# Cross-attention with LoRA: wider projection matmuls in the batch loop, a re-woven prologue, and a new split of weight-fold work between engines

A Trainium2 kernel in raw Bass, reviewed for correctness before it was run.

## The reference

~~~python
import numpy as np
import jax
import jax.numpy as jnp
def _softmax(x, axis=-1):
    return jax.nn.softmax(x, axis=axis)
def _gelu(x):
    return jax.nn.gelu(x, approximate=True)
def _silu(x):
    return jax.nn.silu(x)
def _sigmoid(x):
    return jax.nn.sigmoid(x)
def _layernorm(x, axis=-1, eps=1e-05):
    m = jnp.mean(x, axis=axis, keepdims=True)
    v = jnp.var(x, axis=axis, keepdims=True)
    return (x - m) / jnp.sqrt(v + eps)
def _scatter_add(tgt, idx, src, axis=0):
    return tgt.at[idx].add(src)
def _segment_sum(src, seg, n):
    return jax.ops.segment_sum(src, seg, n)
kernel_name = 'mk_xattn_seq_d1_seqx_r4_582dd6'
def setup_inputs(seed: int=0):
    np.random.seed(seed)
    _w = jnp.asarray
    def _rec_inputs():
        import jax
        import jax.numpy as jnp
        _rk = jax.random.key(seed)
        x = -0.0003929 + 0.9999 * jax.random.normal(jax.random.fold_in(_rk, 1), (8, 256, 1024), jnp.float32)
        _lenS = 256 - jax.random.randint(jax.random.fold_in(_rk, 7), (8,), 0, max(1, 256 // 4) + 1, jnp.int32)
        _lenS2 = 256 - jax.random.randint(jax.random.fold_in(_rk, 8), (8,), 0, max(1, 256 // 4) + 1, jnp.int32)
        _ctx_4096P = jax.random.normal(jax.random.fold_in(_rk, 11), (8, 16, 1024), jnp.float32)
        _ctx_4096c = jax.random.dirichlet(jax.random.fold_in(_rk, 511), 0.3 * jnp.ones((16,), jnp.float32), (8, 256))
        _ctx_4096t = jnp.einsum('bsk,bkd->bsd', _ctx_4096c, _ctx_4096P)
        _ctx_4096t = _ctx_4096t * jax.lax.rsqrt(jnp.mean(jnp.square(_ctx_4096t)) + 1e-12) * 0.953939
        ctx_4096 = 2.81802e-05 + 1.00001 * (_ctx_4096t + 0.3 * jax.random.normal(jax.random.fold_in(_rk, 611), (8, 256, 1024), jnp.float32))
        return (x, ctx_4096)
    x, ctx_4096 = _rec_inputs()
    def _L0_xattn_setup():
        import jax, jax.numpy as jnp
        import numpy as np
        H = 1024
        NH = 32
        NKV = 8
        HD = H // NH
        R = 16
        SCALING = 32.0 / 16.0
        def _lora_linear(x, W, A, B):
            return x @ W + SCALING * (x @ A @ B)
        key = jax.random.key(seed)
        ks = jax.random.split(key, 16)
        d = {'hidden_states': jax.random.normal(ks[0], (4, 256, H), jnp.float32), 'traces': jax.random.normal(ks[1], (4, 256, H), jnp.float32), 'Wq': jax.random.normal(ks[2], (H, H), jnp.float32) * 0.02, 'Aq': jax.random.normal(ks[3], (H, R), jnp.float32) * 0.02, 'Bq': jax.random.normal(ks[4], (R, H), jnp.float32) * 0.02, 'Wk': jax.random.normal(ks[5], (H, NKV * HD), jnp.float32) * 0.02, 'Ak': jax.random.normal(ks[6], (H, R), jnp.float32) * 0.02, 'Bk': jax.random.normal(ks[7], (R, NKV * HD), jnp.float32) * 0.02, 'Wv': jax.random.normal(ks[8], (H, NKV * HD), jnp.float32) * 0.02, 'Av': jax.random.normal(ks[9], (H, R), jnp.float32) * 0.02, 'Bv': jax.random.normal(ks[10], (R, NKV * HD), jnp.float32) * 0.02, 'Wo': jax.random.normal(ks[11], (H, H), jnp.float32) * 0.02, 'Ao': jax.random.normal(ks[12], (H, R), jnp.float32) * 0.02, 'Bo': jax.random.normal(ks[13], (R, H), jnp.float32) * 0.02}
        return d
    _L0_xattn_all = _L0_xattn_setup()
    _L0_xattn_in = {k: v for k, v in _L0_xattn_all.items() if k in ('Wq', 'Aq', 'Bq', 'Wk', 'Ak', 'Bk', 'Wv', 'Av', 'Bv', 'Wo', 'Ao', 'Bo')}
    del _L0_xattn_all
    return {'x': x, 'ctx_4096': ctx_4096, 'L0_xattn_Wq': _L0_xattn_in['Wq'], 'L0_xattn_Aq': _L0_xattn_in['Aq'], 'L0_xattn_Bq': _L0_xattn_in['Bq'], 'L0_xattn_Wk': _L0_xattn_in['Wk'], 'L0_xattn_Ak': _L0_xattn_in['Ak'], 'L0_xattn_Bk': _L0_xattn_in['Bk'], 'L0_xattn_Wv': _L0_xattn_in['Wv'], 'L0_xattn_Av': _L0_xattn_in['Av'], 'L0_xattn_Bv': _L0_xattn_in['Bv'], 'L0_xattn_Wo': _L0_xattn_in['Wo'], 'L0_xattn_Ao': _L0_xattn_in['Ao'], 'L0_xattn_Bo': _L0_xattn_in['Bo']}
def reference(x, ctx_4096, L0_xattn_Wq, L0_xattn_Aq, L0_xattn_Bq, L0_xattn_Wk, L0_xattn_Ak, L0_xattn_Bk, L0_xattn_Wv, L0_xattn_Av, L0_xattn_Bv, L0_xattn_Wo, L0_xattn_Ao, L0_xattn_Bo):
    import jax
    import jax.numpy as jnp
    def _L0_xattn_ref(hidden_states, traces, Wq, Aq, Bq, Wk, Ak, Bk, Wv, Av, Bv, Wo, Ao, Bo):
        import jax, jax.numpy as jnp
        import numpy as np
        H = 1024
        NH = 32
        NKV = 8
        HD = H // NH
        R = 16
        SCALING = 32.0 / 16.0
        def _lora_linear(x, W, A, B):
            return x @ W + SCALING * (x @ A @ B)
        bsz, q_len, _ = hidden_states.shape
        t_len = traces.shape[1]
        groups = NH // NKV
        q = _lora_linear(hidden_states, Wq, Aq, Bq).reshape(bsz, q_len, NH, HD)
        q = jnp.transpose(q, (0, 2, 1, 3))
        k = _lora_linear(traces, Wk, Ak, Bk).reshape(bsz, t_len, NKV, HD)
        v = _lora_linear(traces, Wv, Av, Bv).reshape(bsz, t_len, NKV, HD)
        k = jnp.transpose(k, (0, 2, 1, 3))
        v = jnp.transpose(v, (0, 2, 1, 3))
        k = jnp.repeat(k, groups, axis=1)
        v = jnp.repeat(v, groups, axis=1)
        scores = jnp.einsum('bhqd,bhtd->bhqt', q, k) / jnp.sqrt(jnp.asarray(HD, q.dtype))
        attn = jax.nn.softmax(scores, axis=-1)
        context = jnp.einsum('bhqt,bhtd->bhqd', attn, v)
        context = jnp.transpose(context, (0, 2, 1, 3)).reshape(bsz, q_len, H)
        out = _lora_linear(context, Wo, Ao, Bo)
        return hidden_states + out
    x = _L0_xattn_ref(x, ctx_4096, L0_xattn_Wq, L0_xattn_Aq, L0_xattn_Bq, L0_xattn_Wk, L0_xattn_Ak, L0_xattn_Bk, L0_xattn_Wv, L0_xattn_Av, L0_xattn_Bv, L0_xattn_Wo, L0_xattn_Ao, L0_xattn_Bo)
    return x
_drawn_inputs = setup_inputs
def setup_inputs(seed=0):
    import zlib
    import numpy as np
    out = dict(_drawn_inputs(seed))
    spreads = {}
    factors = {'L0_xattn_Aq': 8.0, 'L0_xattn_Bq': 8.0, 'L0_xattn_Ak': 8.0, 'L0_xattn_Bk': 8.0}
    for name, (base, spread) in spreads.items():
        noise = np.random.default_rng([zlib.crc32(name.encode()), seed]).standard_normal(out[name].shape)
        drawn = base * np.exp(spread * noise) if base else spread * noise
        out[name] = jnp.asarray(drawn.astype(out[name].dtype))
    for name, factor in factors.items():
        out[name] = (out[name] * factor).astype(out[name].dtype)
    return out
~~~

## The kernel before

This version passed the check below.

Parts that the change does not touch are left out, as marked.

~~~python
from contextlib import ExitStack
import concourse.bass as bass
from concourse import mybir
P = 128
NB = 8
S = 256
D = 1024
KT = D // P
HD = 32
NG = 8
GH = 4
KV = NG * HD
R = 4
LORA_SCALE = 2.0
SCORE_SCALE = float(HD) ** -0.5
SLOTS = 4 * NG
AHEAD = 4
RING = 4
M_ROWS = 8
TURN = 2
LORA_O_SLOTS = (5, 8, 9, 12, 13, 20, 21, 24, 25, 28, 29, 33)
SPLIT_SLOTS = ((3, 7, 8, 11), (3, 8, 12, 16))
LOW_SLOTS = (15, 17, 18, 19)
FIRST_SPLIT = (29, 30, 31, 32)
KM = 3 * HD + M_ROWS
FIRST = 3
GROUP_MM = 3 * KT
FILL = 9
DMA = 16
F32 = mybir.dt.float32
F32R = mybir.dt.float32r
ALU = mybir.AluOpType
ACT = mybir.ActivationFunctionType
AXIS = mybir.AxisListType.X
PROLOGUE = [("k", 0, 0), ("k", 1, 0), ("v", 0, 0), ("q", 0, 0), ("q", 1, 0), ("q", 2, 0),
            ("q", 3, 0), ("v", 1, 0)]
PRO_Q = 3
BODY = [("q", 4, 0), ("q", 5, 0), ("q", 6, 0), ("q", 7, 0), ("k", 0, 1), ("k", 1, 1),
        ("q", 0, 1), ("q", 1, 1), ("q", 2, 1), ("q", 3, 1), ("v", 0, 1), ("v", 1, 1)]
LAST = [g for g in BODY if g[2] == 0]
PRO = len(PROLOGUE)
PER = len(BODY)
SPLITS_PER = sum(g[0] != "v" for g in BODY)
SPLITS_PRO = sum(g[0] != "v" for g in PROLOGUE)
assert PER * GROUP_MM == SLOTS * FILL
FOLD_KV, FOLD_Q, FOLD_O = 0, KT, 3 * KT
FOLDS = 5 * KT
WARM_UP = 32
FOLD_SLOTS = (4, 5, 8, 9, 12, 13, 16, 17) + tuple(range(20, 28))
LAST_FILL = 6
OUT_SLOT = 18
OUT_STEPS = (2, 2, 5, 5, 5, 5, 5, 5, 5, 5, 4, 6, 6, 6, 6, 6, 6, 6, 6)
assert sum(OUT_STEPS) == 4 * GROUP_MM
OUT_ROWS = (24, 29, 33, 37)
EARLY, EARLY_FILL = 6, 7
PRODUCTS = (("A11", "B11", 0), ("S4", "B22", 1), ("S2", "T2", 6), ("A12", "B21", 7), ("S3", "T3", 2),
            ("S1", "T1", 3), ("A22", "T4", 4))
P1, P3, P6, P2, P7, P5, P4 = range(7)
ADDED = ("S1", "S2", "S4", "S3")
T1_SLOTS = (30, 30, 31, 31, 33, 33, 34, 34, 35, 36, 36, 37)
W_RING = 10
KV_ROWS, Q_ROWS = 96, 80
SUM_RING = 4
def xattn(nc, xt, ct, xn, wq, wkv, wo, akv, bkv, aq, bq, a4o, b4o, out):
    with ExitStack() as ctx:
        def sb(name, shape, dt):
            return ctx.enter_context(nc.sbuf_tensor(name, shape, dt))
        def sem(name):
            return ctx.enter_context(nc.semaphore(name))
        w_hl = [sb("w_hi", [P, KT, D], F32R), sb("w_lo", [P, KT, D], F32R)]
        wkv_hl = [sb("wkv_hi", [P, KT, 2 * KV], F32R), sb("wkv_lo", [P, KT, 2 * KV], F32R)]
        x_hl = [sb("x_hi", [P, KT, S], F32R), sb("x_lo", [P, KT, S], F32R)]
        c_hl = [sb("c_hi", [P, KT, S], F32R), sb("c_lo", [P, KT, S], F32R)]
        raw = sb("raw", [P, 4, 2 * S], F32)
        q_stage = sb("q_stage", [P, 2, 2, S], F32R)
        k_stage = sb("k_stage", [P, 2, 2, S], F32R)
        q_stack = sb("q_stack", [P, RING, GH, S], F32R)
        k_stack = sb("k_stack", [P, NG, S], F32R)
        v_new = sb("v_new", [P, 2, KV], F32)
        v_sb = sb("v_sb", [P, 2, KV], F32)
        stage = sb("stage", [P, 2 * D], F32)
        lora_o_sb = sb("lora_o", [P, 2, D], F32R)
# ... lines 83 to 125 left out
        banks = ctx.enter_context(nc.psum_tensor("banks", [P, 8, 512], F32))
# ... lines 127 to 131 left out
        q_dram = nc.dram_tensor("q_parts", [4, 2, P, S], F32, kind="Internal").ap()
        k_dram = nc.dram_tensor("k_parts", [2, 2, P, S], F32, kind="Internal").ap()
        r_dram = nc.dram_tensor("r_rows", [2, GH, S], F32, kind="Internal").ap()
        ctx_dram = nc.dram_tensor("context", [NB, NG, P, S], F32, kind="Internal").ap()
# ... lines 136 to 160 left out
        w_hi_done = sem("w_hi_done")
        w_lo_dve = sem("w_lo_dve")
        w_lo_pool = sem("w_lo_pool")
        c_hi_done = sem("c_hi_done")
        c_ready = sem("c_ready")
        x_hi_done = sem("x_hi_done")
        x_ready = sem("x_ready")
        proj_mm = sem("proj_mm")
        proj_hi = sem("proj_hi")
        proj_out = sem("proj_out")
        scores_mm = sem("scores_mm")
        max_done = sem("max_done")
        exp_done = sem("exp_done")
        max_hi = sem("max_hi")
        max_split = sem("max_split")
        max_turned = sem("max_turned")
        max_placed = sem("max_placed")
        consts_zero = sem("consts_zero")
        consts_ready = sem("consts_ready")
# ... lines 180 to 204 left out
        def split_number(i, n):
            return n * SPLITS_PER + (SPLITS_PRO + sum(g[0] != "v" for g in BODY[:i]))
        def end_slot(i, last=False):
            return FIRST + (GROUP_MM * (i + 1) - 1) // (LAST_FILL if last else FILL)
        def fold_tile(f):
# ... lines 210 to 212 left out
            return w_raw[f % W_RING] if f < FOLD_O else w_raw_o[f % 4 + 4 * (f >= FOLD_O + KT)]
        def lora_o_ready(engine):
            engine.wait_ge(lora_ready, 1)
            engine.wait_ge(lora_b_ready, 2)
        def w_landed(f):
            if f < FOLD_O:
                return w_in[f % W_RING], DMA * (f // W_RING + 1)
            return wo_in[f % 4], DMA * ((f - FOLD_O) // 4 + 1)
        def pe_adds(f):
            return f < FOLD_Q or f % 4 == 0 and f < FOLD_O
        def sums_to(f):
            return sum(not pe_adds(i) for i in range(f + 1))
        def adds_to(f):
            return sum(pe_adds(i) for i in range(f + 1))
        def sum_of(f):
            return w_sum[:, (sums_to(f) - 1) % SUM_RING, :]
        def lows_done(engine, f):
            engine.wait_ge(w_lo_dve, adds_to(f))
            if sums_to(f):
                engine.wait_ge(w_lo_pool, sums_to(f))
        def fold_bank(f):
            return banks[:, f % 4, :] if f < FOLD_O else proj_bank[f - FOLD_O not in (2, 3, 6, 7)]
        def w_piece(f, part):
            if f < FOLD_Q:
                return wkv_hl[part][:, f, :]
# ... lines 238 to 240 left out
            return w_hl[part][:, kt, 512 * half:512 * (half + 1)]
        def wo_piece(part, kt, half):
            return w_hl[part][:, kt, 512:1024] if half else wkv_hl[part][:, kt, :]
        def fold_chunks(s):
# ... lines 245 to 264 left out
        def added(name):
            return added_room[name].rearrange("p (a h n) -> p a h n", a=2, h=2)
        def form(p, part):
            return form_room[p][:, 512 * part:512 * (part + 1)].rearrange("p (a h n) -> p a h n", a=2, h=2)
        def row_quarter(rows, i, l):
            return rows[i - 1][:, 512 * (l - 1):512 * l]
        def need(engine, semaphore, value):
            if not isinstance(value, int) or value > 0:
                engine.wait_ge(semaphore, value)
        @block.sync
        def _(sp):
            def wait(semaphore, value):
                sp.wait_ge(semaphore, value)
                if not isinstance(value, int):
                    sp.sem_inc(sp_waits, 1)
            def load_inputs(src, b, j):
                sp.dma_start(raw[:, j, :], src[b, :, 2 * S * j:2 * S * (j + 1)]).then_inc(raw_in[j], DMA)
# ... lines 282 to 294 left out
            def stack_q(g, fills_of_stage, st_before):
# ... lines 296 to 298 left out
                for r, part in enumerate((0, 1, 0)):
                    sp.dma_start(q_stack[HD * r:HD * (r + 1), g % RING].bitcast(F32),
                                 q_dram[g % 4, part].rearrange("(c p) n -> p c n", c=GH)).then_inc(q_stacked[g % RING], DMA)
            def load_ctx(v, i):
                parts = ctx_dram[v].rearrange("(a h) p n -> h p a n", h=2)
                for h in range(2):
                    sp.dma_start(ctx_raw[i][:, :, S * h:S * (h + 1)], parts[h]).then_inc(ctx_in[i], DMA)
            def send_q(g, count):
                wait(proj_out, count)
                sp.dma_start(q_dram[g % 4].rearrange("h p n -> p h n"),
                             q_stage[:, g % 2].bitcast(F32)).then_inc(q_stored[g % 2], DMA)
            def send_k(m, count):
                wait(proj_out, count)
                sp.dma_start(k_dram[m].rearrange("h p n -> p h n"),
                             k_stage[:, m].bitcast(F32)).then_inc(k_stored[m], DMA)
            def stack_k(m, fills, st_before):
                wait(k_stored[m], fills * DMA)
                if not isinstance(st_before, int) or st_before > 0:
                    wait(st_mm, st_before)
                for r, part in enumerate((0, 0, 1)):
                    sp.dma_start(k_stack[HD * r:HD * (r + 1), 4 * m:4 * m + 4].bitcast(F32),
                                 k_dram[m, part].rearrange("(c p) n -> p c n", c=4)).then_inc(k_stacked[m], DMA)
            def load_stack(n, a, b):
                for i in range(2):
# ... lines 323 to 339 left out
            for f in range(FOLD_Q + KT + 2, FOLD_O):
                load_w(f)
            def load_context(b, *chunks):
                for j in chunks:
                    wait(x_ready, (b - 1) * 4 + (j + 1))
                    if b < NB:
                        load_inputs(ct, b, j)
                    else:
                        sp.dma_start(raw[:, j, :].rearrange("p (g n) -> p g n", g=2),
                                     ctx_dram[0, 2 * j:2 * j + 2].rearrange("g p n -> p g n")
                                     ).then_inc(raw_in[j], DMA)
            load_context(1, 0, 1, 2, 3)
            stack_k(0, 1, 0)
            for g in range(4):
                send_q(g, g + PRO_Q + 1)
                if g < 2:
                    stack_q(g, 1, 0)
                elif g == 2:
                    stack_q(2, 2, 0)
                    wait(stack_lo_pool, 4)
                    wait(fold_mm, FOLD_Q + KT + 3)
                    wait(w_summed, sums_to(FOLD_Q + KT + 3))
                    sp.dma_start(stage[:, 0:D], a4o).then_inc(lora_in[2], DMA)
                    sp.dma_start(stage[:, D:2 * D], b4o).then_inc(lora_in[2], DMA)
            for i in range(2):
                sp.sem_inc(ctx_stored[i], DMA)
                sp.sem_inc(r_spread[i], DMA)
            def body(b, first, last):
                unit0 = b * NG
                group0 = b * PER + PRO
# ... lines 370 to 558 left out
        def _(pool):
# ... lines 560 to 610 left out
            def place_max(b, u, hp):
# ... lines 612 to 614 left out
                nc.gpsimd.tensor_tensor(q_stack[rows, u % RING, heads],
                                        turned_sb[rows, u % 2].unsqueeze(1).broadcast_to([M_ROWS, 2, S]),
                                        head_mask[rows, heads].unsqueeze(2).broadcast_to([M_ROWS, 2, S]),
                                        ALU.mult).then_inc(max_placed, 1)
                pool.wait_ge(max_placed, b * (2 * NG) + (2 * u + hp + 1))
            def slot(b, s, first, last):
                u, c = divmod(s, 4)
                if s == 14 and not last:
                    pool.wait_ge(proj_mm, b * PER + (PRO + BODY.index(("q", 7, 0)) + 1))
                    next_high(b, 0)
                if c == TURN and u >= 0 and not (last and u >= NG):
# ... lines 626 to 631 left out
                if s in SPLIT_SLOTS[last]:
                    j = SPLIT_SLOTS[last].index(s)
                    if j == 0:
                        pool.wait_ge(proj_mm, b * PER + PRO)
                    input_split(c_hl, j, b * 2 + 3, c_hi_done, b * 4 + (j + 5), c_ready)
                if s == 5:
                    pool.wait_ge(proj_out, b * PER + PRO)
                    need(pool, ctx_mm, b * NG)
                    nc.gpsimd.tensor_tensor(v_sb[:], v_new[:], ones[:, 0:2].unsqueeze(2).broadcast_to([P, 2, KV]), ALU.mult).then_inc(v_moved, 1)
                    pool.wait_ge(v_moved, b + 1)
                if 14 < s < 18 and not last:
                    next_high(b, s - 14)
# ... lines 644 to 660 left out
            def add_rows(v):
                def add(i, l, what):
                    x = row_quarter(x_rows, i, l)
                    nc.gpsimd.tensor_tensor(x, x, what, ALU.add).then_inc(rows_added, 1)
                pool.wait_ge(copied, v - 1)
                pool.wait_ge(rows_in[0], (v + 1) * DMA)
# ... lines 667 to 680 left out
        def _(act):
            def high(parts, j, done, fills):
                act.wait_ge(raw_in[j], fills * DMA)
                nc.scalar.activation(parts[0][:, 2 * j:2 * j + 2, :].rearrange("p a b -> p (a b)"),
                                     raw[:, j, :], ACT.Copy).then_inc(done, 1)
            def w_high(f):
# ... lines 687 to 690 left out
                else:
                    act.wait_ge(w_summed, sums_to(f))
                    nc.scalar.activation(w_piece(f, 0), sum_of(f), ACT.Copy).then_inc(w_hi_done, 1)
            def proj_high(kind, i, bank, group_id, stored):
                act.wait_ge(proj_mm, group_id + 1)
                if kind == "q":
                    if stored is not None:
                        act.wait_ge(q_stored[i % 2], stored)
                    nc.scalar.activation(q_stage[:, i % 2, 0, :], proj_bank[bank][:, 0:S],
                                         ACT.Copy).then_inc(proj_hi, 1)
                else:
                    if stored is not None:
                        act.wait_ge(k_stored[i], stored)
                    nc.scalar.activation(k_stage[:, i, 0, :], proj_bank[bank][:, 0:S],
                                         ACT.Copy, scale=-SCORE_SCALE).then_inc(proj_hi, 1)
            def exps(b, s):
                u, c = divmod(s, 4)
# ... lines 708 to 726 left out
                nc.scalar.activation(stack_b[n], b_raw[n], ACT.Copy).then_inc(stack_hi_act, 1)
                nc.scalar.activation(stack_a[n][:, 512:], a_raw[n][1], ACT.Copy).then_inc(stack_hi_act, 1)
            def build_stack_o():
                act.wait_ge(lora_in[2], DMA * 2)
                nc.scalar.activation(lora_o[0][:, 512:], stage[:, 512:D], ACT.Copy).then_inc(lora_hi_act, 1)
            def w_highs(*folds):
                for f in folds:
                    w_high(FOLD_Q + f)
            def early_q_high(g):
                proj_high("q", g, (g + PRO_Q) % 2, g + PRO_Q, DMA if g >= 2 else None)
            build_stack(0)
            for f in range(FOLD_Q):
                w_high(f)
                if 2 <= f < 6:
                    high(c_hl, f - 2, c_hi_done, 1)
            build_stack(1)
            proj_high("k", 0, 0, 0, None)
            for j in range(4):
                high(x_hl, j, x_hi_done, 2)
            proj_high("k", 1, 1, 1, None)
            w_highs(*range(8))
            w_highs(8, 9, 10)
            early_q_high(0)
            w_highs(11, 12, 13)
            early_q_high(1)
            w_highs(14, 15)
            early_q_high(2)
            def proj_highs(b, s, last):
                for i, (kind, gi, nxt) in enumerate(LAST if last else BODY):
                    if end_slot(i, last) + 1 == s and kind != "v":
                        fills = b * 4 + (4 * nxt + gi // 2) if kind == "q" else b + 1
                        proj_high(kind, gi, i % 2, b * PER + (PRO + i), fills * DMA)
            def slot(b, s, first, last):
                u, c = divmod(s, 4)
                if last:
# ... lines 762 to 785 left out
            for s in range(FIRST, SLOTS + 4):
                slot(NB - 1, s, False, True)
            def t_high(name, raw_tile, steps):
                act.wait_ge(t_step, steps)
                nc.scalar.activation(wo_forms[name][0], raw_tile, ACT.Copy).then_inc(t_hi, 1)
            def form_high(v, p):
# ... lines 792 to 828 left out
        def _(dve):
            def build_stack(n):
# ... lines 831 to 834 left out
                nc.vector.tensor_tensor(stack_a[n][rows, 0:512], a_raw[n][0][rows], stack_a[n][rows, 0:512],
                                        ALU.subtract).then_inc(stack_lo_dve, 1)
            def build_stack_o(step):
                o_a, o_b, a_dst, b_dst = stage[:, 0:D], stage[:, D:2 * D], *lora_o
                if step == 0:
                    dve.wait_ge(lora_in[2], DMA * 2)
                if step < 6:
                    raw_part, part, i = ((o_b, b_dst, step) if step < 4 else (o_a, a_dst, step - 4))
                    cols = slice(256 * i, 256 * (i + 1))
                    nc.vector.tensor_copy(part[:, cols], raw_part[:, cols]).then_inc(lora_o_part, 1)
                else:
                    kind, i = divmod(step - 6, 2)
# ... lines 847 to 851 left out
                    nc.vector.tensor_tensor(part[rows, cols], raw_part[rows, cols], part[rows, cols], ALU.subtract
                                            ).then_inc((lora_ready if kind == 2 else lora_b_ready) if i else lora_o_part, 1)
            def w_total(f):
                dve.wait_ge(fold_mm, f + 1)
                dve.wait_ge(*w_landed(f))
                if sums_to(f) > SUM_RING:
                    dve.wait_ge(w_lo_pool, sums_to(f) - SUM_RING)
                nc.vector.scalar_tensor_tensor(
                    out=sum_of(f), in0=fold_bank(f), scalar=LORA_SCALE, in1=w_raw_of(f),
                    op0=ALU.mult, op1=ALU.add).then_inc(w_summed, 1)
            def w_low(f):
                dve.wait_ge(w_hi_done, f + 1)
                nc.vector.scalar_tensor_tensor(
                    out=w_piece(f, 1), in0=fold_bank(f), scalar=LORA_SCALE, in1=w_piece(f, 0),
                    op0=ALU.mult, op1=ALU.subtract).then_inc(w_lo_dve, 1)
            def proj_low(kind, i, bank, group_id, splits, moves):
                src = proj_bank[bank][:, 0:S]
                if kind == "v":
                    dve.wait_ge(proj_mm, group_id + 1)
                    need(dve, v_moved, moves)
                    nc.vector.tensor_copy(v_new[:, i, :], src).then_inc(proj_out, 1)
                elif kind == "k":
                    dve.wait_ge(proj_hi, splits)
                    nc.vector.scalar_tensor_tensor(
                        out=k_stage[:, i, 1, :], in0=src, scalar=-SCORE_SCALE, in1=k_stage[:, i, 0, :],
                        op0=ALU.mult, op1=ALU.subtract).then_inc(proj_out, 1)
                else:
                    dve.wait_ge(proj_hi, splits)
                    nc.vector.tensor_tensor(q_stage[:, i % 2, 1, :], src, q_stage[:, i % 2, 0, :],
                                            ALU.subtract).then_inc(proj_out, 1)
            def row_max(b, s):
                u, c = divmod(s, 4)
                dve.wait_ge(scores_mm, b * SLOTS + (s + 1))
                nc.vector.tensor_reduce(out=neg_max[:, u % 2, 2 * c:2 * c + 2],
                                        in_=score_bank[c % 2].rearrange("p (h t) -> p h t", h=2),
                                        axis=AXIS, op=ALU.min).then_inc(max_done, 1)
            def split_max(b, u):
                both = neg_max[:, u % 2, :].rearrange("p (a h) -> p a h", a=2)
                hi, lo = (max_parts[:, :, 3 * HD + GH * i:3 * HD + GH * (i + 1)] for i in range(2))
                dve.wait_ge(max_done, b * SLOTS + (4 * u + 4))
                need(dve, max_turned, b * NG + u)
                nc.vector.tensor_copy(hi.bitcast(F32R), both).then_inc(max_hi, 1)
                dve.wait_ge(max_hi, b * NG + (u + 1))
                nc.vector.tensor_tensor(lo, both, hi, ALU.subtract).then_inc(max_split, 1)
            def reciprocal(b, u):
                dve.wait_ge(exp_done, b * SLOTS + (4 * u + 4))
# ... lines 898 to 905 left out
            def normalize(b, u):
# ... lines 907 to 909 left out
                nc.vector.tensor_tensor(ctx_stage[:, u % 2, :], ctx_bank, scales[:, u % 2, :],
                                        ALU.mult).then_inc(ctx_done, 1)
            def input_low(parts, j, hi_done, ready, count):
                cols = [t[:, 2 * j:2 * j + 2, :].rearrange("p a b -> p (a b)") for t in parts]
                dve.wait_ge(hi_done, count)
                nc.vector.tensor_tensor(cols[1], raw[:, j, :], cols[0], ALU.subtract).then_inc(ready, 1)
            def w_pairs(*pairs):
                for f in pairs:
                    if not pe_adds(f):
                        w_total(f)
                    w_total(f + 1)
                    if pe_adds(f):
                        w_low(f)
            def early_q_low(g):
                proj_low("q", g, (g + PRO_Q) % 2, g + PRO_Q, 3 + g, None)
            build_stack(0)
            for f in range(FOLD_Q):
                w_low(f)
                if 2 <= f < 6:
                    input_low(c_hl, f - 2, c_hi_done, c_ready, f - 1)
            build_stack(1)
            proj_low("k", 0, 0, 0, 1, None)
            for j in range(4):
                input_low(x_hl, j, x_hi_done, x_ready, j + 1)
            proj_low("k", 1, 1, 1, 2, None)
            w_pairs(*range(FOLD_Q, FOLD_Q + KT, 2))
            proj_low("v", 0, 0, PRO_Q - 1, None, 0)
            w_pairs(FOLD_Q + 8, FOLD_Q + 10)
            early_q_low(0)
            w_pairs(FOLD_Q + 12)
            early_q_low(1)
            w_pairs(FOLD_Q + 14)
            early_q_low(2)
            dve.wait_ge(consts_ready, 4)
            def proj_lows(b, s, last):
                for i, (kind, gi, nxt) in enumerate(LAST if last else BODY):
                    if end_slot(i, last) + 1 == s:
                        proj_low(kind, gi, i % 2, b * PER + (PRO + i),
                                 split_number(i + 1, b) if kind != "v" and not last else
                                 b * SPLITS_PER + (SPLITS_PRO + i + 1),
                                 b + 1)
            def first_rows(j):
# ... lines 952 to 955 left out
                nc.vector.tensor_tensor(x_rows[qh][:, cols], first_out_bank(j), x_rows[qh][:, cols],
                                        ALU.add).then_inc(o_out, 1)
            def first_low(j):
                hi, lo = (t[:, 2 * j:2 * j + 2, :].rearrange("p a b -> p (a b)") for t in o_parts[1])
                dve.wait_ge(first_hi, j + 1)
                nc.vector.tensor_tensor(lo, ctx_raw[1][:, j, :], hi, ALU.subtract).then_inc(o_ready, 1)
            def t1_piece(n):
                op, kt = divmod(n, 4)
                if op == 0:
                    if kt == 0:
                        dve.wait_ge(w_lo_pool, sums_to(FOLDS - 1))
                    nc.vector.tensor_tensor(t3_raw[:, kt, :], wo_forms["B12"][0][:, kt, :].bitcast(F32),
                                            wo_forms["B12"][1][:, kt, :].bitcast(F32), ALU.add).then_inc(t_step, 1)
                elif op == 1:
                    if kt == 0:
                        dve.wait_ge(ctx_mm, (NB - 1) * NG + 7)
                    dve.wait_ge(t_step, n - 3)
                    nc.vector.tensor_tensor(t1_raw[:, kt, :], t3_raw[:, kt, :],
                                            wo_forms["B11"][0][:, kt, :].bitcast(F32), ALU.subtract).then_inc(t_step, 1)
                else:
                    dve.wait_ge(t_step, n - 3)
                    nc.vector.tensor_tensor(t1_raw[:, kt, :], t1_raw[:, kt, :],
                                            wo_forms["B11"][1][:, kt, :].bitcast(F32), ALU.subtract).then_inc(t_step, 1)
            def t_sum(place, one, two, how, steps):
                dve.wait_ge(t_step, steps)
                nc.vector.tensor_tensor(place, one, two, how).then_inc(t_step, 1)
            def add_form(name, one, two, how):
                nc.vector.tensor_tensor(added(name), one, two, how).then_inc(form_added, 1)
            def t_low(name, raw_tile, highs):
                dve.wait_ge(t_hi, highs)
                nc.vector.tensor_tensor(wo_forms[name][1], raw_tile, wo_forms[name][0], ALU.subtract).then_inc(t_lo, 1)
            def form_low(v, p):
                dve.wait_ge(form_hi, products_to(v, p))
                nc.vector.tensor_tensor(form(p, 1), form_source(v, p), form(p, 0), ALU.subtract).then_inc(form_lo, 1)
            def slot(b, s, first, last):
                u, c = divmod(s, 4)
# ... lines 992 to 1007 left out
                    reciprocal(b, u)
                if c == 3 and not (first and u < 2):
                    normalize(b, u - 2)
                if last:
                    if s - 1 in FIRST_SPLIT:
                        first_low(FIRST_SPLIT.index(s - 1))
                    for n in range(len(T1_SLOTS)):
                        if T1_SLOTS[n] == s:
                            t1_piece(n)
                if first and s == 0:
                    proj_low("q", 3, EARLY % 2, EARLY, 6, None)
                if s < FIRST:
                    return
                if s == FIRST:
                    proj_low("v", 1, 1, b * PER + (PRO - 1), None, b)
                if first and s in LORA_O_SLOTS:
                    build_stack_o(LORA_O_SLOTS.index(s))
                if not last:
                    proj_lows(b, s, last)
                    if s in LOW_SLOTS:
                        j = LOW_SLOTS.index(s)
                        input_low(x_hl, j, x_hi_done, x_ready, b * 4 + (j + 5))
            for s in range(-AHEAD, FIRST + SLOTS):
                slot(0, s, True, False)
# ... lines 1032 to 1038 left out
            def plain_rows(n):
# ... lines 1040 to 1045 left out
                nc.vector.tensor_tensor(out_rows[h][:, cols], out_bank(n), x_rows[h][:, cols],
                                        ALU.add).then_inc(o_out, 1)
            def put_out(v, p, i, l, added):
                if (i, l) in ((1, 1), (2, 2)):
                    dve.wait_ge(out_stored[i - 1], (v + 1) * DMA)
                dve.wait_ge(rows_added, 4 * (v - 2) + added)
                nc.vector.tensor_tensor(row_quarter(out_rows, i, l), product_bank(p),
                                        row_quarter(x_rows, i, l), ALU.add).then_inc(o_out, 1)
            def take_product(v, p):
                dve.wait_ge(product_mm, products_to(v, p))
                if p == P3:
                    x = row_quarter(x_rows, 1, 2)
                    dve.wait_ge(rows_in[0], (v + 1) * DMA)
                    nc.vector.tensor_tensor(x, product_bank(P3), x, ALU.add).then_inc(p3_added, 1)
                if p == P6:
                    dve.wait_ge(copied, v - 1)
                    need(dve, rows_added, 4 * (v - 3) + 2)
                    nc.vector.tensor_tensor(u2, product_bank(P6), p1_copy[:], ALU.add).then_inc(u_done, 1)
                if p == P2:
                    put_out(v, P2, 1, 1, 1)
                if p == P7:
                    dve.wait_ge(u_done, 2 * (v - 2) + 1)
                    need(dve, rows_added, 4 * (v - 2))
                    nc.vector.tensor_tensor(u3, product_bank(P7), u2, ALU.add).then_inc(u_done, 1)
                if p == P5:
                    put_out(v, P5, 2, 2, 3)
# ... lines 1072 to 1113 left out
        def _(pe):
            def fold_mms(f):
                before = f - (4 if f < FOLD_O else 1)
                if before >= (0 if f < FOLD_O else FOLD_O):
# ... lines 1118 to 1125 left out
                    a, b = stack_a[0][:, P * f:P * (f + 1)], stack_b[0]
                else:
                    kt, half = fold_tile(f)
                    a, b = (stack_a[1], stack_b[1]) if f < FOLD_O else lora_o
                    a, b = a[:, P * kt:P * (kt + 1)], b[:, 512 * half:512 * (half + 1)]
                if pe_adds(f):
                    nc.tensor.matmul(bank, half_ident[:], w_raw_of(f), start=True, stop=False)
                last = nc.tensor.matmul(bank, a, b, start=not pe_adds(f), stop=True)
                last.then_inc(fold_mm, 1)
            def group_step(kind, i, bank, k):
                kt, product = divmod(k, 3)
                w_part, t_part = ((0, 0), (0, 1), (1, 0))[product]
                if kind == "q":
                    lhs, rhs = w_hl[w_part][:, kt, P * i:P * (i + 1)], x_hl[t_part][:, kt, :]
                elif kind == "k":
                    lhs, rhs = wkv_hl[w_part][:, kt, P * i:P * (i + 1)], c_hl[t_part][:, kt, :]
                else:
                    lhs, rhs = c_hl[t_part][:, kt, P * i:P * (i + 1)], wkv_hl[w_part][:, kt, KV:2 * KV]
                mm = nc.tensor.matmul(proj_bank[bank][:, 0:S], lhs, rhs, start=(k == 0),
                                      stop=(k == GROUP_MM - 1))
                if k == GROUP_MM - 1:
                    mm.then_inc(proj_mm, 1)
            def inputs_ready(kind, i, k, batches):
                if i == 0 and kind in "qk" and k % 6 == 0:
                    pe.wait_ge(x_ready if kind == "q" else c_ready, batches * 4 + (k // 6 + 1))
            def scores(b, s):
                u, c = divmod(s, 4)
                qh, hp = divmod(c, 2)
                if c == 0:
# ... lines 1155 to 1183 left out
            def context(b, u):
                need(pe, ctx_done, b * NG + u)
                pe.wait_ge(st_exp, b * SLOTS + (4 * u + 4))
                if u == 0:
                    pe.wait_ge(v_moved, b + 1)
                for t in range(2):
                    for h in range(GH):
# ... lines 1191 to 1195 left out
                last.then_inc(ctx_mm, 1)
            def out_step(i, bank, qh, half, k):
                kt, product = divmod(k, 3)
                w_part, t_part = ((0, 0), (0, 1), (1, 0))[product]
# ... lines 1200 to 1203 left out
                if k == GROUP_MM - 1:
                    mm.then_inc(o_mm, 1)
            pe.wait_ge(ident_ready, 1)
            with pe.Fori(0, WARM_UP // 8) as _:
# ... lines 1208 to 1215 left out
                fold_mms(f)
            def early_step(n):
                j, k = divmod(n, GROUP_MM)
                kind, i, _ = PROLOGUE[j]
                if k == 0 and j >= 2:
                    pe.wait_ge(proj_out, j - 1)
                inputs_ready(kind, i, k, 0)
                if j == 0 and k % 3 == 0:
                    lows_done(pe, k // 3)
                if j == PRO_Q and k % 3 == 0:
                    lows_done(pe, FOLD_Q + k // 3)
                group_step(kind, i, j % 2, k)
            for n in range(2 * GROUP_MM):
                early_step(n)
            pe.wait_ge(stack_lo_dve, 2)
            pe.wait_ge(stack_lo_pool, 3)
            for kt in range(KT):
                if kt == 4:
                    pe.wait_ge(stack_lo_pool, 4)
                fold_mms(FOLD_Q + kt)
                for n in range(3):
                    early_step(2 * GROUP_MM + 3 * kt + n)
            for kt in range(KT):
                fold_mms(FOLD_Q + KT + kt)
                for n in range(9):
                    early_step(3 * GROUP_MM + 9 * kt + n)
            pe.wait_ge(consts_ready, 4)
            def slot(b, s, first, last):
                u, c = divmod(s, 4)
                if last:
                    for f in fold_chunks(s):
                        if f == FOLD_O:
                            lora_o_ready(pe)
                        if f - FOLD_O in (0, 2, 4, 6, 8):
                            pe.wait_ge(proj_out, b * PER + (PRO + (f - FOLD_O) // 2))
                        fold_mms(f)
                if c == TURN and u >= 0 and not (last and u > NG):
# ... lines 1253 to 1262 left out
                for k in todo:
# ... lines 1264 to 1267 left out
                    if step == 0:
                        pe.wait_ge(proj_out, EARLY + j - 1 if s < FIRST else
                                   b * PER + (PRO + j - 1))
                        if last and j >= 1:
                            pe.wait_ge(w_summed, sums_to(FOLD_O + 2 * j - 1))
                    if first and s >= FIRST and k == 0:
                        lows_done(pe, FOLD_O - 1)
                    if nx:
                        inputs_ready(kind, i, step, b + 1)
                    group_step(kind, i, j % 2, step)
                if last:
                    for step in out_group(s):
                        j, k = divmod(step, GROUP_MM)
                        half, qh = divmod(j, 2)
                        if step == 0:
                            pe.wait_ge(c_ready, 4 * NB + 4)
                            pe.wait_ge(w_summed, sums_to(FOLD_O + KT - 1))
                        if k == 0 and j == 1:
                            pe.wait_ge(o_out, 1)
# ... lines 1287 to 1310 left out
            def product(v, p):
# ... lines 1312 to 1322 left out
                for k in range(12):
                    kt, part = divmod(k, 3)
                    w_part, a_part = ((0, 0), (0, 1), (1, 0))[part]
                    mm = nc.tensor.matmul(product_bank(p), form_room[p][:, 512 * a_part + P * kt:512 * a_part + P * (kt + 1)],
                                          wo_forms[weight][w_part][:, kt, :],
                                          start=(k == 0), stop=(k == 11))
                mm.then_inc(product_mm, 1)
            for v in range(2, NB):
                for p in range(7):
                    product(v, p)
def kernel(**inputs):
# ... lines 1334 to 1372 left out
    args = [nc.dram_tensor(n, a.shape, mybir.dt.from_np(a.dtype), kind="ExternalInput").ap()
            for n, a in arrays.items()]
    out = nc.dram_tensor("out", (NB, S, D), F32, kind="ExternalOutput").ap()
# ... lines 1376 to 1379 left out
~~~

## The change

The hi and lo halves of the inputs and of the K/V weights move into shared tensors. One 512-column matmul then computes the hi-by-hi and hi-by-lo products of a projection together, leaving two matmuls per K tile instead of three. The vector engine adds the second half of the bank while it forms the low parts. The prologue is re-ordered so that the first Q group and the first V group are woven among the weight folds, with more folds adding their base weight on the tensor engine and fewer on the vector engine.

~~~diff
--- before.py
+++ after.py
@@ -31,11 +31,12 @@
 F32R = mybir.dt.float32r
 ALU = mybir.AluOpType
 ACT = mybir.ActivationFunctionType
 AXIS = mybir.AxisListType.X
-PROLOGUE = [("k", 0, 0), ("k", 1, 0), ("v", 0, 0), ("q", 0, 0), ("q", 1, 0), ("q", 2, 0),
+PROLOGUE = [("k", 0, 0), ("k", 1, 0), ("q", 0, 0), ("v", 0, 0), ("q", 1, 0), ("q", 2, 0),
             ("q", 3, 0), ("v", 1, 0)]
-PRO_Q = 3
+PRO_V = 3
+PRO_Q = (2, 4, 5, 6)
 BODY = [("q", 4, 0), ("q", 5, 0), ("q", 6, 0), ("q", 7, 0), ("k", 0, 1), ("k", 1, 1),
         ("q", 0, 1), ("q", 1, 1), ("q", 2, 1), ("q", 3, 1), ("v", 0, 1), ("v", 1, 1)]
 LAST = [g for g in BODY if g[2] == 0]
 PRO = len(PROLOGUE)
@@ -57,8 +58,10 @@
             ("S1", "T1", 3), ("A22", "T4", 4))
 P1, P3, P6, P2, P7, P5, P4 = range(7)
 ADDED = ("S1", "S2", "S4", "S3")
 T1_SLOTS = (30, 30, 31, 31, 33, 33, 34, 34, 35, 36, 36, 37)
+WEAVE = (((),) + ((("v", 3),),) * 3 + ((("q", 3),),) * 3 + ((("q", 6),),)
+         + ((("q", 9),), (("v", 9),), (("v", 6), ("n", 3)), (("n", 9),), (("n", 9),), (("n", 9),), (("n", 9),), (("n", 9),)))
 W_RING = 10
 KV_ROWS, Q_ROWS = 96, 80
 SUM_RING = 4
 def xattn(nc, xt, ct, xn, wq, wkv, wo, akv, bkv, aq, bq, a4o, b4o, out):
@@ -67,11 +70,12 @@
             return ctx.enter_context(nc.sbuf_tensor(name, shape, dt))
         def sem(name):
             return ctx.enter_context(nc.semaphore(name))
         w_hl = [sb("w_hi", [P, KT, D], F32R), sb("w_lo", [P, KT, D], F32R)]
-        wkv_hl = [sb("wkv_hi", [P, KT, 2 * KV], F32R), sb("wkv_lo", [P, KT, 2 * KV], F32R)]
-        x_hl = [sb("x_hi", [P, KT, S], F32R), sb("x_lo", [P, KT, S], F32R)]
-        c_hl = [sb("c_hi", [P, KT, S], F32R), sb("c_lo", [P, KT, S], F32R)]
+        wkv_both = sb("wkv_both", [P, 2, KT, 2 * KV], F32R)
+        x_both = sb("x_both", [P, 2, KT, S], F32R)
+        c_both = sb("c_both", [P, 2, KT, S], F32R)
+        wkv_hl, x_hl, c_hl = ([t[:, i] for i in range(2)] for t in (wkv_both, x_both, c_both))
         raw = sb("raw", [P, 4, 2 * S], F32)
         q_stage = sb("q_stage", [P, 2, 2, S], F32R)
         k_stage = sb("k_stage", [P, 2, 2, S], F32R)
         q_stack = sb("q_stack", [P, RING, GH, S], F32R)
@@ -166,8 +170,9 @@
         x_hi_done = sem("x_hi_done")
         x_ready = sem("x_ready")
         proj_mm = sem("proj_mm")
         proj_hi = sem("proj_hi")
+        proj_part = sem("proj_part")
         proj_out = sem("proj_out")
         scores_mm = sem("scores_mm")
         max_done = sem("max_done")
         exp_done = sem("exp_done")
@@ -218,9 +223,9 @@
             if f < FOLD_O:
                 return w_in[f % W_RING], DMA * (f // W_RING + 1)
             return wo_in[f % 4], DMA * ((f - FOLD_O) // 4 + 1)
         def pe_adds(f):
-            return f < FOLD_Q or f % 4 == 0 and f < FOLD_O
+            return f < FOLD_Q or f in (FOLD_Q + 1, FOLD_Q + 3, FOLD_Q + 5, FOLD_Q + 7, FOLD_Q + 8, FOLD_Q + 12)
         def sums_to(f):
             return sum(not pe_adds(i) for i in range(f + 1))
         def adds_to(f):
             return sum(pe_adds(i) for i in range(f + 1))
@@ -347,12 +352,12 @@
                     else:
                         sp.dma_start(raw[:, j, :].rearrange("p (g n) -> p g n", g=2),
                                      ctx_dram[0, 2 * j:2 * j + 2].rearrange("g p n -> p g n")
                                      ).then_inc(raw_in[j], DMA)
-            load_context(1, 0, 1, 2, 3)
             stack_k(0, 1, 0)
             for g in range(4):
-                send_q(g, g + PRO_Q + 1)
+                send_q(g, PRO_Q[g] + 1)
+                load_context(1, g)
                 if g < 2:
                     stack_q(g, 1, 0)
                 elif g == 2:
                     stack_q(2, 2, 0)
@@ -732,23 +737,23 @@
             def w_highs(*folds):
                 for f in folds:
                     w_high(FOLD_Q + f)
             def early_q_high(g):
-                proj_high("q", g, (g + PRO_Q) % 2, g + PRO_Q, DMA if g >= 2 else None)
+                proj_high("q", g, PRO_Q[g] % 2, PRO_Q[g], DMA if g >= 2 else None)
             build_stack(0)
             for f in range(FOLD_Q):
                 w_high(f)
                 if 2 <= f < 6:
                     high(c_hl, f - 2, c_hi_done, 1)
             build_stack(1)
             proj_high("k", 0, 0, 0, None)
-            for j in range(4):
+            for j in range(3):
                 high(x_hl, j, x_hi_done, 2)
             proj_high("k", 1, 1, 1, None)
-            w_highs(*range(8))
-            w_highs(8, 9, 10)
+            high(x_hl, 3, x_hi_done, 2)
+            w_highs(*range(9))
             early_q_high(0)
-            w_highs(11, 12, 13)
+            w_highs(9, 10, 11, 12, 13)
             early_q_high(1)
             w_highs(14, 15)
             early_q_high(2)
             def proj_highs(b, s, last):
@@ -863,9 +868,9 @@
                 dve.wait_ge(w_hi_done, f + 1)
                 nc.vector.scalar_tensor_tensor(
                     out=w_piece(f, 1), in0=fold_bank(f), scalar=LORA_SCALE, in1=w_piece(f, 0),
                     op0=ALU.mult, op1=ALU.subtract).then_inc(w_lo_dve, 1)
-            def proj_low(kind, i, bank, group_id, splits, moves):
+            def narrow_low(kind, i, bank, group_id, splits, moves):
                 src = proj_bank[bank][:, 0:S]
                 if kind == "v":
                     dve.wait_ge(proj_mm, group_id + 1)
                     need(dve, v_moved, moves)
@@ -878,8 +883,30 @@
                 else:
                     dve.wait_ge(proj_hi, splits)
                     nc.vector.tensor_tensor(q_stage[:, i % 2, 1, :], src, q_stage[:, i % 2, 0, :],
                                             ALU.subtract).then_inc(proj_out, 1)
+            def proj_low(kind, i, bank, group_id, splits, moves):
+                main, minor = (proj_bank[bank][:, S * n:S * (n + 1)] for n in range(2))
+                if kind == "v":
+                    dve.wait_ge(proj_mm, group_id + 1)
+                    need(dve, v_moved, moves)
+                    nc.vector.tensor_copy(v_new[:, i, :], main).then_inc(proj_part, 1)
+                    dve.wait_ge(proj_part, group_id + 1)
+                    nc.vector.tensor_tensor(v_new[:, i, :], minor, v_new[:, i, :], ALU.add).then_inc(proj_out, 1)
+                elif kind == "k":
+                    hi, lo = (k_stage[:, i, n, :] for n in range(2))
+                    dve.wait_ge(proj_hi, splits)
+                    nc.vector.scalar_tensor_tensor(out=lo, in0=main, scalar=-SCORE_SCALE, in1=hi,
+                                                   op0=ALU.mult, op1=ALU.subtract).then_inc(proj_part, 1)
+                    dve.wait_ge(proj_part, group_id + 1)
+                    nc.vector.scalar_tensor_tensor(out=lo, in0=minor, scalar=-SCORE_SCALE, in1=lo,
+                                                   op0=ALU.mult, op1=ALU.add).then_inc(proj_out, 1)
+                else:
+                    hi, lo = (q_stage[:, i % 2, n, :] for n in range(2))
+                    dve.wait_ge(proj_hi, splits)
+                    nc.vector.tensor_tensor(lo, main, hi, ALU.subtract).then_inc(proj_part, 1)
+                    dve.wait_ge(proj_part, group_id + 1)
+                    nc.vector.tensor_tensor(lo, minor, lo, ALU.add).then_inc(proj_out, 1)
             def row_max(b, s):
                 u, c = divmod(s, 4)
                 dve.wait_ge(scores_mm, b * SLOTS + (s + 1))
                 nc.vector.tensor_reduce(out=neg_max[:, u % 2, 2 * c:2 * c + 2],
@@ -920,23 +947,37 @@
                     w_total(f + 1)
                     if pe_adds(f):
                         w_low(f)
             def early_q_low(g):
-                proj_low("q", g, (g + PRO_Q) % 2, g + PRO_Q, 3 + g, None)
+                narrow_low("q", g, PRO_Q[g] % 2, PRO_Q[g], 3 + g, None)
+            dve.sem_inc(proj_part, PRO)
             build_stack(0)
             for f in range(FOLD_Q):
                 w_low(f)
                 if 2 <= f < 6:
                     input_low(c_hl, f - 2, c_hi_done, c_ready, f - 1)
             build_stack(1)
-            proj_low("k", 0, 0, 0, 1, None)
-            for j in range(4):
+            narrow_low("k", 0, 0, 0, 1, None)
+            def x_low(j):
                 input_low(x_hl, j, x_hi_done, x_ready, j + 1)
-            proj_low("k", 1, 1, 1, 2, None)
-            w_pairs(*range(FOLD_Q, FOLD_Q + KT, 2))
-            proj_low("v", 0, 0, PRO_Q - 1, None, 0)
-            w_pairs(FOLD_Q + 8, FOLD_Q + 10)
+            x_low(0)
+            x_low(1)
+            narrow_low("k", 1, 1, 1, 2, None)
+            w_total(FOLD_Q)
+            w_total(FOLD_Q + 2)
+            x_low(2)
+            w_low(FOLD_Q + 1)
+            w_total(FOLD_Q + 4)
+            x_low(3)
+            w_low(FOLD_Q + 3)
+            w_total(FOLD_Q + 6)
+            w_low(FOLD_Q + 5)
+            w_low(FOLD_Q + 7)
+            w_low(FOLD_Q + 8)
             early_q_low(0)
+            w_total(FOLD_Q + 9)
+            w_pairs(FOLD_Q + 10)
+            narrow_low("v", 0, PRO_V % 2, PRO_V, None, 0)
             w_pairs(FOLD_Q + 12)
             early_q_low(1)
             w_pairs(FOLD_Q + 14)
             early_q_low(2)
@@ -1013,14 +1054,14 @@
                         first_low(FIRST_SPLIT.index(s - 1))
                     for n in range(len(T1_SLOTS)):
                         if T1_SLOTS[n] == s:
                             t1_piece(n)
-                if first and s == 0:
-                    proj_low("q", 3, EARLY % 2, EARLY, 6, None)
+                if first and s == 1:
+                    narrow_low("q", 3, EARLY % 2, EARLY, 6, None)
                 if s < FIRST:
                     return
                 if s == FIRST:
-                    proj_low("v", 1, 1, b * PER + (PRO - 1), None, b)
+                    (narrow_low if first else proj_low)("v", 1, 1, b * PER + (PRO - 1), None, b)
                 if first and s in LORA_O_SLOTS:
                     build_stack_o(LORA_O_SLOTS.index(s))
                 if not last:
                     proj_lows(b, s, last)
@@ -1131,19 +1172,38 @@
                 if pe_adds(f):
                     nc.tensor.matmul(bank, half_ident[:], w_raw_of(f), start=True, stop=False)
                 last = nc.tensor.matmul(bank, a, b, start=not pe_adds(f), stop=True)
                 last.then_inc(fold_mm, 1)
-            def group_step(kind, i, bank, k):
+            def narrow_step(kind, i, bank, k):
                 kt, product = divmod(k, 3)
                 w_part, t_part = ((0, 0), (0, 1), (1, 0))[product]
                 if kind == "q":
-                    lhs, rhs = w_hl[w_part][:, kt, P * i:P * (i + 1)], x_hl[t_part][:, kt, :]
+                    still, moving = w_hl[w_part][:, kt, P * i:P * (i + 1)], x_hl[t_part][:, kt, :]
                 elif kind == "k":
-                    lhs, rhs = wkv_hl[w_part][:, kt, P * i:P * (i + 1)], c_hl[t_part][:, kt, :]
+                    still, moving = wkv_hl[w_part][:, kt, P * i:P * (i + 1)], c_hl[t_part][:, kt, :]
                 else:
-                    lhs, rhs = c_hl[t_part][:, kt, P * i:P * (i + 1)], wkv_hl[w_part][:, kt, KV:2 * KV]
-                mm = nc.tensor.matmul(proj_bank[bank][:, 0:S], lhs, rhs, start=(k == 0),
-                                      stop=(k == GROUP_MM - 1))
+                    still, moving = c_hl[t_part][:, kt, P * i:P * (i + 1)], wkv_hl[w_part][:, kt, KV:2 * KV]
+                mm = nc.tensor.matmul(proj_bank[bank][:, 0:S], still, moving, start=(k == 0), stop=(k == GROUP_MM - 1))
+                if k == GROUP_MM - 1:
+                    mm.then_inc(proj_mm, 1)
+            def group_step(kind, i, bank, k):
+                kt, piece = divmod(k, 3)
+                narrow, wide = (0, 2) if kt == KT - 1 else (2, 0)
+                if piece not in (narrow, wide):
+                    return
+                part = int(piece == narrow)
+                if kind == "q":
+                    still, moving = w_hl[part][:, kt, P * i:P * (i + 1)], x_both
+                elif kind == "k":
+                    still, moving = wkv_hl[part][:, kt, P * i:P * (i + 1)], c_both
+                else:
+                    still, moving = c_hl[part][:, kt, P * i:P * (i + 1)], wkv_both
+                cols = slice(KV, 2 * KV) if kind == "v" else slice(0, S)
+                if piece == narrow:
+                    mm = nc.tensor.matmul(proj_bank[bank][:, 0:S], still, moving[:, 0, kt, cols], start=False, stop=False)
+                else:
+                    mm = nc.tensor.matmul(proj_bank[bank].rearrange("p (a n) -> p a n", a=2), still, moving[:, :, kt, cols],
+                                          start=(k == 0), stop=(k == GROUP_MM - 1))
                 if k == GROUP_MM - 1:
                     mm.then_inc(proj_mm, 1)
             def inputs_ready(kind, i, k, batches):
                 if i == 0 and kind in "qk" and k % 6 == 0:
@@ -1221,25 +1281,24 @@
                     pe.wait_ge(proj_out, j - 1)
                 inputs_ready(kind, i, k, 0)
                 if j == 0 and k % 3 == 0:
                     lows_done(pe, k // 3)
-                if j == PRO_Q and k % 3 == 0:
+                if j == PRO_Q[0] and k % 3 == 0:
                     lows_done(pe, FOLD_Q + k // 3)
-                group_step(kind, i, j % 2, k)
+                narrow_step(kind, i, j % 2, k)
             for n in range(2 * GROUP_MM):
                 early_step(n)
             pe.wait_ge(stack_lo_dve, 2)
             pe.wait_ge(stack_lo_pool, 3)
-            for kt in range(KT):
-                if kt == 4:
+            starts = {"q": PRO_Q[0] * GROUP_MM, "v": PRO_V * GROUP_MM, "n": PRO_Q[1] * GROUP_MM}
+            for n, pieces in enumerate(WEAVE):
+                if n == 4:
                     pe.wait_ge(stack_lo_pool, 4)
-                fold_mms(FOLD_Q + kt)
-                for n in range(3):
-                    early_step(2 * GROUP_MM + 3 * kt + n)
-            for kt in range(KT):
-                fold_mms(FOLD_Q + KT + kt)
-                for n in range(9):
-                    early_step(3 * GROUP_MM + 9 * kt + n)
+                fold_mms(FOLD_Q + n)
+                for group, steps in pieces:
+                    for _ in range(steps):
+                        early_step(starts[group])
+                        starts[group] += 1
             pe.wait_ge(consts_ready, 4)
             def slot(b, s, first, last):
                 u, c = divmod(s, 4)
                 if last:
@@ -1273,9 +1332,9 @@
                     if first and s >= FIRST and k == 0:
                         lows_done(pe, FOLD_O - 1)
                     if nx:
                         inputs_ready(kind, i, step, b + 1)
-                    group_step(kind, i, j % 2, step)
+                    (narrow_step if s < FIRST else group_step)(kind, i, j % 2, step)
                 if last:
                     for step in out_group(s):
                         j, k = divmod(step, GROUP_MM)
                         half, qh = divmod(j, 2)
~~~

## The check

The check is the build for the chip, then a run in the instruction-level simulator with its race detector on. The run must end, and the outputs must be finite and agree with the reference within bounds. The ways it can end:

A. it passes
B. a data race: two accesses to the same memory (SBUF, PSUM or DRAM) that nothing orders, a PSUM bank conflict among them
C. a semaphore race: a wait that different increments can meet, or an increment or clear that is not ordered with a wait and can change what the wait sees
D. deadlock or hang: instructions wait on each other for ever, whether the build finds the cycle, the simulator stops, or the run times out
E. NaN or inf turns up in an output or on the way
F. wrong values: finite, but they differ from the reference by more than the check allows
G. a read of memory that was never written or still holds another tile's data, or an access out of bounds
H. the build refuses the kernel: no space, an operand or instruction that the hardware rules do not allow, or a check of the builder such as low-precision accumulation
I. the chip stops the program with an error

## The review, before the run

**Wide groups.** In `group_step`, tiles 0 to 6 run wide at piece 0 and narrow at piece 2. Tile 7 runs narrow first and wide last.
- Step 0 is therefore a 512-column `start=True`, and step 23 is a 512-column `stop=True` that carries `proj_mm`.
- Wide uses the hi stationary part against `moving[:, :, kt, cols]`, giving hi·hi in columns 0–255 and hi·lo in 256–511. Narrow adds lo·hi to the first half, where bits are already set.
- The three products match `narrow_step`. The output is 512 fp32, exactly one bank.

**Readers of the bank.** ACT copies the main half and DVE waits on `proj_hi`. DVE writes `lo`, waits on `proj_part`, then adds `minor`.
- Only the second operation increments `proj_out`, so PE cannot reuse the bank before both reads finish.
- Each DVE operation has one PSUM input.
- K scales both halves by `-SCORE_SCALE`. V waits on `v_moved` before its first write.

**`proj_part` counts.** It starts at `PRO` = 8, and the first wide group has id 8 and waits for 9.
- The twelve groups of a batch follow in id order. `("v",1,1)` is taken at the next `s == FIRST` with id b·12+7.
- The last batch starts from 92, and its first group waits for 93.
- DVE is the only incrementer and the only waiter.

**Narrow against wide pairing.** PE uses `narrow_step` for `s < FIRST`, which is only groups 6 and 7. DVE uses `narrow_low` for q3 and, when `first`, for v1. They agree.

**`WEAVE`.** It has 16 entries: q 9+6+9 = 24, v 9+9+6 = 24, n 3+45 = 48.
- Completion order is k0, k1, q0 (n=8), v0 (n=10), q1 (n=13), q2 (n=15), matching ids 0–5 and the DVE order of `proj_out`.
- Bank reuse waits `proj_out >= j-1`: q0 ≥1, v0 ≥2, q1 ≥3, q2 ≥4. q0 and v0 are open together but in banks 0 and 1.

**Folds.** With F = `FOLD_Q`, sums are F+0,2,4,6,9,10,11,13,14,15 and adds are F+1,3,5,7,8,12.
- DVE issues both lists in ascending order, so `sums_to` and `adds_to` match `w_summed` and `w_lo_dve` (8+6 = 14).
- F+8 needs F+4 summed (3). F+12 needs `w_lo_dve` ≥13, given by `w_low(F+8)` before q0's low.
- ACT emits highs in order 0–15, with F+8 ahead of `early_q_high(0)`.
- q0 tile 6 needs `x_ready` 4 and `w_lo_pool` 4, both produced from work that does not wait on it.
- `w_total(F+9)` needs `w_lo_pool` ≥1. No cycle was found.
- The `stage` reload waits for `fold_mm` 19 and seven sums, covering folds 16–19.

**SP.** `load_context(1, g)` waits for `x_ready` g+1, which follows both reads of that raw chunk.
- Chunk 3 now comes after `send_q(3, 7)`, so it depends on q3's low at DVE slot 1. Its consumer is the pool split at slot 11.
- PE needs `proj_out` 7 only at slot 3. The shift from slot 0 to 1 closes no loop.

**Views.** `t[:, i]` drops a dimension as `q_stage[:, g % 2]` already does. Total memory is unchanged. A wide read spans hi and lo of one tile while other chunks may be written. The interleaved `ctx_raw` loads already rely on exact strided overlap.

**Numerics.** `hi` rounds the main sum only, and `lo` absorbs the remainder plus the minor sum. The pair still carries roughly fp32 accuracy.

**Least trust.** The new `pe_adds` set reaches unshown code: `load_w`'s slot release, the PE waits in `fold_mms`, and the pool's lows. If any of these hard-coded the old every-fourth pattern, a race or a hang would follow. The visible parts go through `pe_adds`, `sums_to` and `adds_to`, apart from DVE's prologue, where the choice and order of the `w_total` and `w_low` calls is mostly written out by hand for the new set. The unshown PSUM views are the other doubt, but folds already use all 512 columns of `proj_bank`.

Chances: A 80%, B 6%, C 2%, D 5%, E 1%, F 2%, G 1%, H 3%, I 0%.
Forecast: A

## The result

The version passed the check. It also gave the right result on a Trainium2 chip.

## Why

The result settles that the whole passes; it does not test the places one by one. What follows reads the printed lines. Every slip named is not run.

**One bank, three products.** Step 0 of a group is a 512-column matmul with `start=(k == 0)`, so the narrow matmuls with `start=False` add onto columns already written. At tile 7, `narrow, wide = (0, 2) if kt == KT - 1 else (2, 0)` makes step 23 the wide one. That step carries `stop` and `proj_mm`, and it comes after every other matmul of the group. A `start` repeated inside the group would have thrown away the partial sum.

**Two reads before the bank is released.** DVE reads `main`, then `minor`. Only the second operation ends in `.then_inc(proj_out, 1)`, and PE waits on `proj_out` before reusing a bank. With `proj_out` on the first operation, PE could have written under the read of `minor`. Splitting the sum into two operations also gives each one a single PSUM input. According to the Trainium skill's page on PSUM, a second PSUM input of a VectorE instruction is read as zeros.

**Write, then read, on one engine.** The second operation reads what the first wrote, and `dve.wait_ge(proj_part, group_id + 1)` stands between them. The count fits: `dve.sem_inc(proj_part, PRO)` gives 8, group 8 raises it to 9 and waits for 9. In the second batch, the V group taken at `s == FIRST` has id 19, raises 19 to 20 and waits for 20. The first group of the last batch has id 92 and waits for 93.

**Narrow and wide must match on both engines.** PE chooses by `s < FIRST`; DVE uses `narrow_low` for q3 and `(narrow_low if first else proj_low)` for the V group. Had the first batch's V group gone through `proj_low`, it would have added a half that its narrow matmuls never wrote. Its `proj_part` wait would also have asked for 8, a value already there, and so held nothing.

**The weave against DVE's order.** With F for `FOLD_Q`, the last nine q0 steps come after fold F+8 in PE's code. Tile 7 waits for `w_lo_dve` ≥ 12 and `w_lo_pool` ≥ 4. In DVE's code `w_low(FOLD_Q + 7)` stands before `early_q_low(0)`, and its fold stands on PE before those q0 steps. If `early_q_low(0)` had stood before `w_low(FOLD_Q + 7)`, DVE would have waited for q0's high part and PE for a low still behind it, a cycle.

`proj_out` rises in the order k0, k1, q0, v0, q1, q2 on DVE, the order in which PE finishes them. So q1's wait for 3 means q0 and q2's wait for 4 means v0.

**Counted releases of folds.** `sums_to` and `adds_to` are right only if each list is processed in ascending order. DVE does so: totals F+0, 2, 4, 6, 9, 10, 11, 13, 14, 15 and lows F+1, 3, 5, 7, 8, 12. A swap of two could have met a wait with the wrong tile.

**Chunk loads.** `load_context(1, g)` still waits for `x_ready` g + 1, which follows the last read of that `raw` chunk. The last load now also waits behind `send_q(3, PRO_Q[3] + 1)`; PE asks for `proj_out` 7 at slot 3 and DVE gives it at slot 1.

**Not settled.** The bodies of `load_w`, the pool's lows, and the waits near the top of `fold_mms` are not printed; that they follow `pe_adds` is inferred from the pass. The margin of the numbers is not shown, nor whether the change is faster.

## On a chip

The Trainium skill's VectorE page reports stale reads between two neighbouring operations with no semaphore between them. Here the code waits on `proj_part`, and the chip run gave the right result. How many chip runs were made is not shown.

## The review in hindsight

The forecast was right. The deciding step was following each wide group from `group_step` to `proj_low`: the same groups are narrow on PE and on DVE, `proj_part` starts at 8 and meets 9, and "Only the second operation increments `proj_out`". The second was the count of `WEAVE`, which gave the finishing order of the groups and matched it with DVE's order.

One link was thin. "No cycle was found" gives F+8, F+12, `w_total(F+9)` and tile 6 of q0, but not tile 7, which asks for the most: `w_lo_dve` ≥ 12. The printed order of `w_low(FOLD_Q + 7)` before `early_q_low(0)` on DVE, and of fold F+7 before those q0 steps on PE, closes it together with ACT's order, where `w_highs(*range(9))` stands before `early_q_high(0)`.

The doubt about the pattern in `pe_adds` reaching omitted code was fairly placed. The pass answers it for this version only.

## What to carry to other kernels

When a PSUM group grows a second half, check that the bank is released after the readers of both halves have finished, and that producer and consumer choose narrow or wide by conditions that pick the same groups. When one VectorE operation becomes two that pass a value through SBUF, put a counted wait between them and check its start value against the first group id that uses it. When work is re-woven across engines, list each engine's order and check every counted wait against it, the last tile included.
